# A change to a kernel

A Trainium2 kernel in raw Bass. Each change is traced through the code before it is run; then its result is given, and at the end why.

## The inputs

From the reference program:

~~~python
kernel_name = 'mk_decoder_preln_d1_seqx_r4_f1fa40'
~~~

The reference program's inputs, by name, type and shape:

~~~text
x: float32 [8, 256, 512]
ctx_2048: float32 [8, 256, 512]
mask_Bx1x2048_fk1: float32 [8, 1, 512]
L0_attn_W_qkv: float32 [8192, 512]
L0_attn_W_z: float32 [4096, 512]
L0_attn_W_b: float32 [32, 512]
L0_attn_W_a: float32 [32, 512]
L0_attn_conv_w: float32 [8192, 1, 4]
L0_attn_dt_bias: float32 [32]
L0_attn_A_log: float32 [32]
L0_attn_norm_w: float32 [128]
L0_attn_W_out: float32 [512, 4096]
L0_xattn_Wq: float32 [256, 256]
L0_xattn_bq: float32 [256]
L0_xattn_Wk: float32 [256, 256]
L0_xattn_bk: float32 [256]
L0_xattn_Wv: float32 [256, 256]
L0_xattn_bv: float32 [256]
L0_ffn_W1: float32 [2048, 512]
L0_ffn_W2: float32 [512, 2048]
L0_ffn_W3: float32 [2048, 512]
~~~

## The kernel

This version passes the check below. Parts that the changes do not touch are left out, as marked.

~~~python
from contextlib import ExitStack
import numpy as np
import concourse.bass as bass
from concourse import mybir
F32 = mybir.dt.float32
F32R = mybir.dt.float32r
F16 = mybir.dt.float16
ALU = mybir.AluOpType
ACT = mybir.ActivationFunctionType
AX_X = mybir.AxisListType.X
P = 128
BATCH, SEQ, HID = 8, 256, 512
TILES = BATCH * SEQ // P
TOK = BATCH * SEQ
KT = HID // P
HK, PV, TAPS = 16, 2, 4
NV = HK * PV
CHUNKS = 2 + 2 * PV
WIN = 512
NSEC = TOK // WIN
PIECES = CHUNKS + PV
# ... lines 22 to 29 left out
HC = HID // (2 * BATCH)
# ... lines 31 to 37 left out
class Event:
    def __init__(self, sem, per_round):
        self.sem, self.n = sem, per_round
    def wait(self, eng, rnd, idx):
        if isinstance(rnd, Section):
            eng.wait_ge(self.sem, rnd.head * (NSEC * self.n) + (rnd.k * self.n + idx + 1))
        else:
            eng.wait_ge(self.sem, rnd * self.n + (idx + 1))
    def wait_before(self, eng, rnd):
# ... lines 47 to 49 left out
        elif not isinstance(rnd, int) or rnd > 0:
# ... lines 51 to 62 left out
def layernorm_transposed(nc, tag, x_all, cols, xh, xl, prefetch=None):
    with ExitStack() as ctx:
# ... lines 65 to 80 left out
        if prefetch is not None:
# ... lines 82 to 85 left out
        def _(dve):
# ... lines 87 to 102 left out
            def lower_parts(r):
                for u in range(4):
                    i = r * 4 + u
                    dve.wait_ge(hi_done, i + 1)
                    dve.tensor_tensor(xl[:, :, bass.ds(i * P, P)],
                                      bank[u][:, :].rearrange("p (k t) -> p k t", k=KT),
                                      xh[:, :, bass.ds(i * P, P)].bitcast(F32), ALU.subtract).then_inc(lo_done, 1)
# ... lines 110 to 115 left out
        def _(act):
# ... lines 117 to 121 left out
            for i in range(TILES):
                act.wait_ge(turned, i + 1)
                act.activation(xh[:, :, bass.ds(i * P, P)],
                               bank[i % 4][:, :].rearrange("p (k t) -> p k t", k=KT), ACT.Copy).then_inc(hi_done, 1)
        @block.tensor
        def _(pe):
            def four(r):
                for u in range(4):
# ... lines 130 to 133 left out
                    for k in range(KT):
# ... lines 135 to 139 left out
def gates(nc, xh, xl, wab_d, gate_const, cols, beta, decay_rows):
    with ExitStack() as ctx:
        m = Memory(nc, ctx)
        w = m.sb("wab", [P, KT, 2 * NV])
        wh = m.sb("wab_hi", [P, KT, 2 * NV], F32R)
        wl = m.sb("wab_lo", [P, KT, 2 * NV], F32R)
# ... lines 146 to 168 left out
        def _(pe):
            pe.wait_ge(split, 2)
            for w in range(NSEC):
# ... lines 172 to 174 left out
                for k in range(KT):
                    for a, b in ((wh, xh), (wl, xh), (wh, xl)):
                        mm = pe.matmul(wide[w % 2][0:2 * NV, :], a[:, k, :], b[:, k, w * WIN:(w + 1) * WIN],
                                       start=(n == 0), stop=(n == 3 * KT - 1))
                        n += 1
                mm.then_inc(product, 1)
            for i in range(TILES):
                pe.wait_ge(taken, i * P // WIN + 1)
# ... lines 183 to 186 left out
            for i in range(TILES):
                j = i * P // WIN
                pe.transpose((wide + bank)[j][0:NV, (i * P) % WIN:(i * P) % WIN + P], decay[:, i, :], cols["ident"])\
# ... lines 190 to 214 left out
        def _(act):
            act.preload_act_table_set(LOG_EXP)
            for w in range(NSEC):
                act.wait_ge(product, w + 1)
                act.activation(gt[:, w * WIN:(w + 1) * WIN], wide[w % 2][0:2 * NV, :], ACT.Copy).then_inc(taken, 1)
# ... lines 220 to 229 left out
            act.activation(sp[:, :, :], sp[:, :, :], ACT.Ln, bias=cols["one"]).then_inc(astep, 1)
            for w in range(NSEC):
                act.wait_ge(rows_turned, (w + 1) * WIN // P)
                act.activation(gt[0:NV, w * WIN:(w + 1) * WIN], (wide + bank)[w][0:NV, :], ACT.Exp).then_inc(rows_done, 1)
def delta_net(nc, y_all, xh, xl, w_d, conv_w, cols, lmask, half_mask, beta, decay_rows):
    with ExitStack() as ctx:
        m = Memory(nc, ctx)
        NM = 2 * PV
        WIDE = 5
        WC = KT * P
        KEY, QUERY, VALUE, GATE = 0, 1, 2, 2 + PV
        w_raw = m.sb("w_raw", [P, RING, WC])
        w_hi = m.sb("w_hi", [P, CHUNKS, WC], F32R)
        w_lo = m.sb("w_lo", [P, CHUNKS, WC], F32R)
        wo_hi = m.sb("wo_hi", [P, PV, HID], F32R)
        wo_lo = m.sb("wo_lo", [P, PV, HID], F32R)
        cin = [m.sb(f"conv_in{i}", [P, 2, SEQ + TAPS - 1]) for i in range(2)]
        cv = [m.sb(f"conv_{n}", [P, WIN]) for n in ("k", "q", "v0", "v1")]
        ez = [m.sb(f"exp_z{p}", [P, WIN]) for p in range(PV)]
        sz = [m.sb(f"silu_z{p}", [P, WIN]) for p in range(PV)]
        ksq = m.sb("square", [P, WIN])
        krn = m.sb("rnorm", [P, WIN])
        kn = m.sb("k_normed", [P, WIN])
        v_t = m.sb("v_tok", [P, 2, NM * P])
        v_r = m.sb("rhs_rounded", [P, NM * P], F32R)
        tu0 = m.sb("t_and_u0", [P, 2 * NM * P], F16)
        beta_diag = m.sb("beta_diag", [P, NM, TRI + 2])
        dec = m.sb("decays", [P, NM, TRI + 2])
        a_t = m.sb("a_t", [P, NM, TRI])
        b_t = m.sb("b_t", [P, NM, TRI])
        a_n = m.sb("i_minus_a", [P, 2, NM * P], F16)
        ez16 = [e[:, :].bitcast(F16) for e in ez]
        W = NM * P
        H = W // 2
        pair = [tu0[:, :], ez16[1][:, 0:2 * W]]
        t_i, u_i = [x[:, 0:W] for x in pair], [x[:, W:2 * W] for x in pair]
        x_l = [[m.sb(f"x_l{c}_{lv}", [P, W], F16) for lv in range(1, LEVELS)] for c in range(2)]
        u_f = m.sb("u_final", [P, 2, NM * P], F32R)
        d0 = m.sb("delta_first", [P, NM * P], F32R)
        res = m.sb("residual", [P, NM * P], F32R)
        beta_s = m.sb("beta_section", [P, 4, PV])
        conv_t = m.sb("conv_w_section", [P, GATE * TAPS])
        delta = [v_t[:, c, :] for c in range(2)]
        g_hi, g_lo = [u_f[:, p, :] for p in range(PV)], [d0, res]
        osq = [ksq, kn]
        gat = [krn, ksq]
        pj = [m.ps(f"pj{i}") for i in range(2)]
        xp = [m.ps(f"xp{i}") for i in range(2)]
        tp, up = m.ps("tp"), m.ps("up")
        ms = [m.ps(f"ms{i}") for i in range(2)]
        tu_bank = (tp, ms[1])
        kq_bank, sum_bank = (ms[0], ms[1], up, ms[0]), (tp, ms[1])
        E = {}
        for name, n in dict(
                pj=4, cin=4, c3=4, cv=12, pz=2, ez=2, zc=2, e1=2, lz=2, rz=2, sz=2,
                beta_s=1, bd=8, conv_t=1,
                ksq=1, kssp=1, kss=1, kln=1, krn=1, kn=1, kq=4, dec=4,
                vt=2, vc=2, vr=1, at=4, bt=4, an=2, u0=2, t0=2,
                xp=2 * LEVELS - 2, xm=2 * (WIDE - 1), xa=6, tu=2 * LEVELS - 2, tc=2 * LEVELS - 2, uc=2,
                d0p=2, d0=2, rd0=2, rp=2, res=2, dp2=2, delta=2, cp=1, rhs1=1, rhs1r=1,
                op=2, osq=2, oss=2, oln=2, ors=2, g1=2, g2=2, ghi=2, glo=2, y=4, yadd=4).items():
            E[name] = m.event("e_" + name, n)
        w_loaded = [m.event(f"w_loaded{i}", 16 * PIECES // RING) for i in range(RING)]
        w_rounded, w_split = m.event("w_rounded", PIECES), m.event("w_split", PIECES)
        pads, ones_set = m.sem("pads"), m.sem("ones_set")
        rows_in = m.event("decay_rows_in", 32)
        ident, ident16, ones = cols["ident"], cols["ident16"], cols["ones"]
        block = ctx.enter_context(nc.Block())
        def by_mat(ap):
            return ap.rearrange("p (m t) -> p m t", m=NM)
        def mat(q):
            return slice(q * P, (q + 1) * P)
        def slot(q):
            return q % PV * 2 + q // PV
        def half(q):
            return slice(q * (P // 2), (q + 1) * (P // 2))
        def runs(ap, lv, odd=0):
            b = 1 << lv
            return ap.rearrange("p (n r) -> p n r", r=2 * b)[:, :, odd * b:(odd + 1) * b]
        def half_pair(c, lv):
# ... lines 310 to 317 stand in the diff
                    if j >= 2:
                        E["c3"].wait(pe, t, j - 2)
                elif j < VALUE:
                    E["vc"].wait(pe, s, j)
                elif j < GATE:
# ... lines 323 to 335 stand in the diff
            E["bt"].wait_before(pe, t)
            pe.matmul(ms[0][:, :], ones, ksq[:, :], start=True, stop=True).then_inc(E["kssp"].sem, 1)
        def pe_kq(pe, t, i):
            if i == 0:
                E["kn"].wait(pe, t, 0)
            if i == 2:
                E["cv"].wait(pe, t, QUERY * 3 + 2)
            if i == 3:
                E["at"].wait(pe, t, 1)
            bank, right, o = kq_bank[i], (kn, cv[QUERY])[i // 2], (i % 2) * SEQ
            pe.matmul(bank[:, 0:SEQ], kn[:, o:o + P], right[:, o:o + SEQ], start=True, stop=False,
                      skip_group_check=True)
            pe.matmul(bank[:, SEQ:TRI], kn[:, o + P:o + SEQ], right[:, o + P:o + SEQ], start=False, stop=True,
                      skip_group_check=True).then_inc(E["kq"].sem, 1)
        def pe_values(pe, s, c):
            if c == 0:
                E["cv"].wait(pe, s, (VALUE + PV - 1) * 3 + 2)
            E["zc"].wait_before(pe, s)
            for q in range(NM):
                o = (q // PV) * SEQ + c * P
                mm = pe.transpose(pj[c][:, mat(q)], cv[VALUE + q % PV][:, o:o + P], ident)
            mm.then_inc(E["vt"].sem, 1)
        def pe_out_norms(pe, s, p, more):
            E["osq"].wait(pe, s, p)
# ... lines 360 to 381 stand in the diff
                E["oln"].wait(pe, s + -1, c)
            for q in range(NM):
                mm = pe.matmul(tu_bank[c][:, mat(q)], u_i[c][:, mat(q)], ident16, start=(q == 0),
                               stop=(q == NM - 1), skip_group_check=True)
            mm.then_inc(E["t0"].sem, 1)
        def pe_x(pe, s, lv, c, after_out):
            E["tc"].wait(pe, s, 2 * (lv - 1) + c)
            if lv == 1 and after_out:
                E["g1"].wait(pe, s + -1, c)
            for q in range(NM):
                mm = pe.matmul(xp[c][:, half(q)], a_n[:, c, mat(q)], runs(t_i[c][:, mat(q)], lv),
                               start=(q == 0), stop=(q == NM - 1), skip_group_check=True)
            mm.then_inc(E["xp"].sem, 1)
        def pe_tu(pe, s, lv, c):
            if lv < WIDE:
                E["xm"].wait(pe, s, 2 * (lv - 1) + c)
            else:
                E["xa"].wait(pe, s, 2 * c + 1 if lv == WIDE else 4 + c)
            x = x_l[c][lv - 1]
            if lv < LEVELS - 1:
                for q in range(NM):
                    pe.matmul(tu_bank[c][:, half(q)], u_i[c][:, mat(q)], runs(x[:, mat(q)], lv), start=(q == 0),
                              stop=False, skip_group_check=True)
                for q in range(NM):
                    mm = pe.matmul(tu_bank[c][:, half(NM + q)], x[:, mat(q)], runs(u_i[c][:, mat(q)], lv, 1),
                                   start=False, stop=(q == NM - 1), skip_group_check=True)
            else:
                for q in range(NM):
                    mm = pe.matmul(tu_bank[c][:, mat(q)], x[:, mat(q)], u_i[c][:, mat(q)], start=(q == 0),
                                   stop=(q == NM - 1), skip_group_check=True)
            mm.then_inc(E["tu"].sem, 1)
        def pe_group(pe, bank, left, right, event):
            for q in range(NM):
                mm = pe.matmul(bank[:, mat(q)], left(q), right[:, mat(q)], start=(q == 0), stop=(q == NM - 1),
# ... lines 416 to 426 stand in the diff
                pe_out_norms(pe, s + -1, 0, True)
                pe_out_norms(pe, s + -1, 1, True)
            proj(KEY, 0)
# ... lines 430 to 461 stand in the diff
            if nxt:
                pe_kq(pe, s + 1, 0)
                pe_kq(pe, s + 1, 1)
            E["rhs1r"].wait(pe, s, 0)
            pe_group(pe, xp[0], lambda q: u_f[:, 1, mat(q)], v_r, "d0p")
            proj(GATE + 1, 0)
            E["d0"].wait(pe, s, 1)
            pe_group(pe, xp[1], lambda q: a_t[:, q, SEQ:TRI], d0[:, :].bitcast(F32), "rp")
            proj(GATE + 1, 1)
            E["res"].wait(pe, s, 1)
            pe_group(pe, tp, lambda q: u_f[:, 1, mat(q)], res, "dp2")
            if nxt:
                pe_kq(pe, s + 1, 2)
                pe_kq(pe, s + 1, 3)
            E["delta"].wait(pe, s, 1)
            E["bt"].wait(pe, s, 3)
            for p in range(PV):
                for bl in range(2):
                    q = bl * PV + p
                    o = bl * SEQ
                    pe.matmul(xp[p][:, o:o + SEQ], delta[0][:, mat(q)], b_t[:, q, 0:SEQ],
                              start=(bl == 0), stop=False, skip_group_check=True)
                    mm = pe.matmul(xp[p][:, o + P:o + SEQ], delta[1][:, mat(q)],
                                   b_t[:, q, SEQ:TRI], start=False, stop=True, skip_group_check=True)
                mm.then_inc(E["op"].sem, 1)
# ... lines 487 to 494 stand in the diff
                pe_kq(pe, first, i)
        def pe_epilogue(pe, s, hk):
            for p in range(PV):
                pe_out_norms(pe, s, p, False)
            for i in range(4):
                pe_y(pe, s, hk, i, ("zc", s, 0))
        def act_conv(act, t, j):
            E["pj"].wait(act, t, j)
            if j < 2:
                E["cv"].wait_before(act, t)
            else:
                E["cv"].wait(act, t, (j - 2) * 3 + 2)
            (E["kq"], E["kq"], E["vt"], E["vt"])[j].wait_before(act, t)
            E["conv_t"].wait(act, t, 0)
            act.activation(cin[j % 2][:, :, TAPS - 1:],
                           pj[j % 2][:, :].rearrange("p (b t) -> p b t", b=2), ACT.Copy)\
               .then_inc(E["cin"].sem, 1)
            act.activation(cv[j][:, :], pj[j % 2][:, :], ACT.Copy,
                           scale=conv_t[:, j * TAPS + TAPS - 1:(j + 1) * TAPS])\
               .then_inc(E["c3"].sem, 1)
        def act_gate(act, s, p):
            E["pz"].wait(act, s, p)
            E["sz"].wait_before(act, s)
            act.activation(ez[p][:, :], pj[p][:, :], ACT.Exp, scale=-1.0).then_inc(E["ez"].sem, 1)
            E["g2"].wait_before(act, s)
            act.activation(sz[p][:, :], pj[p][:, :], ACT.Copy).then_inc(E["zc"].sem, 1)
        def act_sigmoid(act, s, p):
            E["e1"].wait(act, s, p)
            act.activation(ez[p][:, :], ez[p][:, :], ACT.Ln).then_inc(E["lz"].sem, 1)
            E["lz"].wait(act, s, p)
            act.activation(ez[p][:, :], ez[p][:, :], ACT.Exp, scale=-1.0).then_inc(E["rz"].sem, 1)
        def act_square(act, t, s):
            E["cv"].wait(act, t, KEY * 3 + 2)
            if s is not None:
                E["glo"].wait_before(act, s)
            act.activation(ksq[:, :], cv[KEY][:, :], ACT.Square).then_inc(E["ksq"].sem, 1)
        def act_norms(act, t):
            E["kss"].wait(act, t, 0)
            act.activation(krn[:, :], krn[:, :], ACT.Ln, scale=SS_SCALE).then_inc(E["kln"].sem, 1)
            E["kln"].wait(act, t, 0)
            act.activation(krn[:, :], krn[:, :], ACT.Exp, scale=-0.5, bias=cols["half_ln_scale"])\
               .then_inc(E["krn"].sem, 1)
        def act_out_norms(act, s, p):
            E["oss"].wait(act, s, p)
            act.activation(gat[p][:, :], sum_bank[p][:, :], ACT.Ln, scale=1.0 / P, bias=cols["rms_eps"])\
               .then_inc(E["oln"].sem, 1)
            E["oln"].wait(act, s, p)
            act.activation(gat[p][:, :], gat[p][:, :], ACT.Exp, scale=-0.5).then_inc(E["ors"].sem, 1)
        def act_out_squares(act, s):
            for p in range(PV):
                E["op"].wait(act, s, p)
                act.activation(osq[p][:, :], xp[p][:, :], ACT.Square).then_inc(E["osq"].sem, 1)
        def act_round_gated(act, s, p):
            E["g2"].wait(act, s, p)
            act.activation(g_hi[p][:, :], gat[p][:, :], ACT.Copy).then_inc(E["ghi"].sem, 1)
        def act_section(act, s, bp, hk, prev, nxt, first, more):
            if prev:
                act_out_squares(act, s + -1)
            for c in range(2):
                E["vt"].wait(act, s, c)
                act.activation(v_t[:, c, :], pj[c][:, :], ACT.Copy).then_inc(E["vc"].sem, 1)
            for p in range(PV):
                if prev:
                    act_out_norms(act, s + -1, p)
            for c in range(2):
                E["t0"].wait(act, s, c)
                if c == 1:
                    E["sz"].wait_before(act, s)
                act.activation(t_i[c], tu_bank[c][:, :], ACT.Copy).then_inc(E["tc"].sem, 1)
            if nxt:
                act_conv(act, s + 1, KEY)
            for lv in range(1, LEVELS):
                if lv >= WIDE:
                    for c in range(2):
                        act_x(act, s, lv, c)
                for c in range(2):
                    E["tu"].wait(act, s, 2 * (lv - 1) + c)
                    if lv < LEVELS - 1:
                        act.activation(half_pair(c, lv),
                                       tu_bank[c][:, :].rearrange("p (a n i) -> p a n i", a=2, i=1 << lv), ACT.Copy)\
# ... lines 575 to 577 left out
                if lv in (1, 2, 3) and nxt:
                    act_conv(act, s + 1, QUERY + lv - 1)
                if lv == 1 and prev:
                    for p in range(PV):
                        act_round_gated(act, s + -1, p)
                if lv == 4:
                    E["vc"].wait(act, s, 0)
                    act.activation(v_r[:, :], v_t[:, 0, :], ACT.Copy).then_inc(E["vr"].sem, 1)
                    if bp == 2 and more:
                        for j in (VALUE, VALUE + 1):
                            E["pj"].wait(act, s + 1, j)
                            act_weights(act, hk + 1, j)
                    if bp == 0 and not first:
                        for j in (GATE, GATE + 1):
                            E["pz"].wait(act, s + -1, j - GATE)
                            act_weights(act, hk, j)
                if lv == 3 and bp == 2 and more:
                    for j in (KEY, QUERY):
                        E["pj"].wait(act, s + 1, j)
                        act_weights(act, hk + 1, j)
                if lv == 1 and bp == 1 and not first:
# ... lines 599 to 601 left out
                if lv == 5 and nxt:
# ... lines 603 to 605 left out
            if nxt:
# ... lines 607 to 610 left out
            if nxt:
# ... lines 612 to 615 left out
            if nxt:
# ... lines 617 to 620 left out
        def piece(j):
            return (w_hi[:, j, :], w_lo[:, j, :]) if j < CHUNKS else (wo_hi[:, j - CHUNKS, :], wo_lo[:, j - CHUNKS, :])
        def act_weights(act, hk_w, j):
            w_loaded[j % RING].wait(act, hk_w, 16 * (j // RING) + 15)
            act.activation(piece(j)[0], w_raw[:, j % RING, :], ACT.Copy).then_inc(w_rounded.sem, 1)
        def dve_weights(dve, hk_w, j):
            w_rounded.wait(dve, hk_w, j)
            hi, lo = piece(j)
            dve.tensor_tensor(lo, w_raw[:, j % RING, :], hi.bitcast(F32), ALU.subtract).then_inc(w_split.sem, 1)
# ... lines 630 to 637 left out
        def act_beta(act, t, q):
# ... lines 639 to 641 left out
            for c in range(2):
                o = c * (SEQ + 1) + 1
                act.activation(beta_diag[:, slot(q), o:o + P], ident, ACT.Copy,
                               scale=beta_s[:, 2 * (q // PV) + c, q % PV:q % PV + 1]).then_inc(E["bd"].sem, 1)
        def act_prologue(act):
            first = Section(0, 0)
            act.wait_ge(pads, 5)
            for q in range(NM):
                act_beta(act, first, q)
            for j in range(RING):
                act_weights(act, 0, j)
            for j in range(GATE):
                act_conv(act, first, j)
            for j in range(RING, PIECES):
                act_weights(act, 0, j)
            act_square(act, first, None)
            act_norms(act, first)
        def act_epilogue(act, s, hk):
            act_out_squares(act, s)
            for p in range(PV):
                act_out_norms(act, s, p)
            for p in range(PV):
                act_round_gated(act, s, p)
        def dve_beta(dve, s, bp, hk):
            E["bd"].wait_before(dve, s)
            dve.tensor_scalar(beta_s[:, :, :], beta[:, 4 * bp:4 * bp + 4, bass.ds(hk * PV, PV)], 1.0, None, ALU.mult)\
               .then_inc(E["beta_s"].sem, 1)
        def dve_conv_weights(dve, t, hk):
            E["cv"].wait_before(dve, t)
            E["c3"].wait_before(dve, t)
            dve.tensor_scalar(conv_t[:, :], conv_w[:, bass.ds(hk * (GATE * TAPS), GATE * TAPS)], 1.0, None, ALU.mult)\
               .then_inc(E["conv_t"].sem, 1)
        def dve_conv(dve, t, j, between=()):
            for tap in (2, 1, 0):
                if tap == 2:
                    E["conv_t"].wait(dve, t, 0)
                    E["cin"].wait(dve, t, j)
                    E["c3"].wait(dve, t, j)
# ... lines 680 to 702 left out
        def dve_table(dve, t, b, c, out, kq, done, after):
            E["kq"].wait(dve, t, kq)
            E["dec"].wait(dve, t, b * PV + PV - 1)
            sl = (slice(0, SEQ), slice(SEQ, TRI))[c]
            o = c + after
            dve.tensor_tensor(out[:, b * PV:(b + 1) * PV, sl], dec[:, b:NM:2, sl.start + o:sl.stop + o],
                              kq_bank[kq][:, sl].unsqueeze(1).to_broadcast([P, PV, sl.stop - sl.start]), ALU.mult)\
# ... lines 710 to 712 left out
        def dve_b(dve, s, prev):
            if prev:
                E["op"].wait(dve, s + -1, PV - 1)
# ... lines 716 to 718 left out
        def dve_gated_rest(dve, s, p):
            E["ghi"].wait(dve, s, p)
            dve.tensor_tensor(g_lo[p][:, :], gat[p][:, :], g_hi[p][:, :].bitcast(F32), ALU.subtract)\
# ... lines 722 to 735 left out
        def dve_gated(dve, s):
            for p in range(PV):
# ... lines 738 to 740 left out
            for p in range(PV):
# ... lines 742 to 744 left out
        def dve_y(dve, s, bp, i):
            E["y"].wait(dve, s, i)
            E["yadd"].wait_before(dve, s)
            dve.tensor_tensor(y_all[:, 4 * bp + i, :], y_all[:, 4 * bp + i, :], pj[i % 2][:, :],
                              ALU.add).then_inc(E["yadd"].sem, 1)
# ... lines 750 to 759 left out
        def dve_section(dve, s, bp, hk, prev, nxt, first, more):
            t, nhk, nbp = s + 1, (nxt or (0, 0))[0], (nxt or (0, 0))[1]
            dve_inverse(dve, s)
            dve_b(dve, s, prev)
            if prev:
                dve_gated(dve, s + -1)
            if nxt:
                dve_conv_weights(dve, t, nhk)
                dve_beta(dve, t, nbp, nhk)
            for lv in range(1, LEVELS):
                if lv in (5, 6) and prev:
                    dve_y(dve, s + -1, prev[1], 2 * lv - 9)
# ... lines 772 to 778 left out
                if lv in (2, 3) and prev:
                    dve_gated_rest(dve, s + -1, lv - 2)
                if lv in (2, 3) and bp == 1 and not first:
                    dve_weights(dve, hk, CHUNKS + lv - 2)
                if lv == 4 and prev:
                    dve_y(dve, s + -1, prev[1], 0)
                if lv < 5 and nxt:
                    dve_conv(dve, t, lv - 1)
                if lv == 4 and bp == 2 and more:
                    dve_weights(dve, hk + 1, KEY)
                    dve_weights(dve, hk + 1, QUERY)
                if lv == 5 and prev:
                    dve_y(dve, s + -1, prev[1], 2)
                if lv == 5 and bp == 0 and not first:
                    dve_weights(dve, hk, GATE)
                    dve_weights(dve, hk, GATE + 1)
                if lv == 5 and bp == 2 and more:
                    dve_weights(dve, hk + 1, VALUE)
                    dve_weights(dve, hk + 1, VALUE + 1)
            dve_rest(dve, s, 0)
            if nxt:
                dve_norm_guard(dve, t)
            dve_residual(dve, s, 0)
            if nxt:
# ... lines 803 to 805 left out
            if nxt:
# ... lines 807 to 811 left out
            if nxt:
# ... lines 813 to 815 left out
            if nxt:
                dve_a(dve, t, 0, 0)
            dve_residual(dve, s, 1)
            if nxt:
# ... lines 820 to 824 left out
            if nxt:
# ... lines 826 to 828 left out
        def dve_prologue(dve):
            first = Section(0, 0)
            dve.wait_ge(pads, 4)
            dve.wait_ge(ones_set, 2 * (LEVELS - 1))
            dve_conv_weights(dve, first, 0)
            dve_beta(dve, first, 0, 0)
            for j in range(RING):
                dve_weights(dve, 0, j)
            for j in range(GATE):
                dve_conv(dve, first, j)
            for j in range(RING, PIECES):
                dve_weights(dve, 0, j)
            dve_norm_guard(dve, first)
            dve_normed(dve, first)
            for q in range(NM):
                dve_decays(dve, first, q)
            for b in range(2):
                for c in range(2):
                    dve_a(dve, first, b, c)
        def dve_epilogue(dve, s, hk):
            dve_gated(dve, s)
            for p in range(PV):
# ... lines 851 to 853 left out
        def run(eng, prologue, section, epilogue):
            def head(hk, first, last):
                for bp in range(NSEC):
                    prev = (hk, bp - 1) if bp else None if first else (hk - 1, NSEC - 1)
                    nxt = (hk, bp + 1) if bp < NSEC - 1 else None if last else (hk + 1, 0)
                    section(eng, Section(hk, bp), bp, hk, prev, nxt, first, not last)
# ... lines 860 to 863 left out
        def load_weights(sp, hk, pieces):
            for j in pieces:
                if j >= RING:
                    w_split.wait(sp, hk, j - RING)
                elif hk:
                    w_split.wait(sp, hk - 1, j + PIECES - RING)
                sp.dma_start(w_raw[:, j % RING, :], w_d[hk, j]).then_inc(w_loaded[j % RING].sem, 16)
        def load_decays(sp, hk, bp):
            if hk or bp:
                E["at"].wait(sp, hk * NSEC + bp - 1, 3)
                E["bt"].wait(sp, hk * NSEC + bp - 1, 3)
            else:
                sp.wait_ge(pads, 4)
            rows = decay_rows[bp, hk * PV:(hk + 1) * PV, :].rearrange("p (b t) -> (p b) t", b=2).unsqueeze(0)
# ... lines 878 to 880 left out
        def _(sp):
# ... lines 882 to 884 left out
            for hk in range(HK):
                for bp in range(1, NSEC):
                    load_decays(sp, hk, bp)
# ... lines 888 to 895 left out
        def _(pool):
# ... lines 897 to 903 left out
            for hk in range(HK):
                for bp in range(NSEC):
                    s = hk * NSEC + bp
                    for p in range(PV):
# ... lines 908 to 943 left out
HH = XH // 2
# ... lines 945 to 950 left out
def cross_attention(nc, x_all, cols, a, down_parts):
    with ExitStack() as ctx:
# ... lines 953 to 977 left out
        half = m.sb("x_half", [P, 2])
        RP = 8
# ... lines 980 to 998 left out
        E = {n: m.event("x_" + n, k) for n, k in dict(
            tn=2, src=32, mb=16, mr4=16, mbq=1, mval=2, mhi=2, mhs=2, mst=2,
            pq=1, pk=1, pv=1, full=2, hi=2, lo=2, vsb=1, vz=2, st0=16 * 10, st1=16 * 10,
# ... lines 1002 to 1012 left out
        def _(sp):
            for dst, key in ((wq[:, :, :], "x_wq"), (wk[:, :, :], "x_wk"), (wv[:, :, :], "x_wv"),
                             (bqk[:, :, :], "x_bqk"), (bv[:, :], "x_bv"), (sel[:, :], "x_sel"),
                             (mcol[:, :, :], "mask_col"), (half[:, :], "x_half")):
# ... lines 1017 to 1022 left out
            def load(b, first):
                if not first:
# ... lines 1025 to 1032 left out
            def parts(u, f, side):
                E["hi"].wait(sp, u, side)
                sp.dma_start(parts_d[f, side, 0], qk_hi[side][:, :].bitcast(F32)).then_inc(E["sw"].sem, 16)
                E["lo"].wait(sp, u, side)
                sp.dma_start(parts_d[f, side, 1], qk_lo[side][:, :].bitcast(F32)).then_inc(E["sw"].sem, 16)
            def stack(u, f, e, before):
                if before is not None:
                    E["s2"].wait(sp, before, 16 * e + 15)
                elif u:
# ... lines 1042 to 1044 left out
                for r in range(4):
                    for side, dst in ((0, qs[f]), (1, ks[f])):
                        part = (r >> 1) if side == 0 else (r & 1)
                        sp.dma_start(dst[r * XD:(r + 1) * XD, e:HH:2, :].bitcast(F32),
                                     parts_d[f, side, part].rearrange("(j e d) t -> e d j t", e=2, d=XD)[e])\
                            .then_inc(done.sem, 16)
            def stack_masks(b, f, e):
                done = E["st0"] if e == 0 else E["st1"]
                E["mst"].wait(sp, b, 1)
                for side, dst in ((0, qs[f]), (1, ks[f])):
                    sp.dma_start(dst[R_MASK:R_MASK + 4, e:HH:2, :].bitcast(F32),
                                 mst[:, side, :].bitcast(F32).unsqueeze(1).to_broadcast([4, QD, HID]))\
# ... lines 1057 to 1065 left out
            def start():
                load_mask(0)
                load(0, True)
                for side in range(2):
                    parts(0, 0, side)
# ... lines 1071 to 1073 left out
                for side in range(2):
                    parts(1, 1, side)
# ... lines 1076 to 1100 left out
        def pe_queries(pe, u, b, f):
# ... lines 1102 to 1106 left out
            for k in range(2):
                mm = pe.matmul(pb[:, :], wq[:, k, f * P:(f + 1) * P], tn[:, k, :], start=(k == 0), stop=(k == 1))
            mm.then_inc(E["pq"].sem, 1)
        def pe_keys(pe, u, b, f):
            E["full"].wait(pe, u, 0)
            E["src"].wait(pe, b, 31)
            for k in range(2):
                mm = pe.matmul(pb[:, :], wk[:, k, f * P:(f + 1) * P], src[:, k, :], start=(k == 0), stop=(k == 1))
            mm.then_inc(E["pk"].sem, 1)
        def pe_down_weights(pe, u, b, f, has1, has2):
# ... lines 1117 to 1120 left out
            elif has1:
# ... lines 1122 to 1126 left out
        def pe_source_values(pe, f, keys_before):
# ... lines 1128 to 1132 left out
            for st in range(4):
                for k in range(2):
                    mm = pe.matmul(pb[:, st * P:(st + 1) * P], src[:, k, st * P:(st + 1) * P],
                                   wv[:, k, f * P:(f + 1) * P], start=(st == 0 and k == 0),
                                   stop=(st == 3 and k == 1), skip_group_check=True)
            mm.then_inc(E["pv"].sem, 1)
        def pe_pass1(pe, u, f, n):
            if n == 0:
                E["st0"].wait(pe, u, 16 * 10 - 1)
            elif n == 16:
# ... lines 1143 to 1170 left out
        def pe_values(pe, u, f, k):
# ... lines 1172 to 1177 left out
            for j in range(QD):
                mm = pe.matmul(av[e][32 * j:32 * j + 32, :], vz[f][:, st, 2 * j + e, :], pt[:, (4 * k + j) % RP, :],
                               start=(st == 0), stop=(st == 3))
            mm.then_inc(E["av"].sem, 1)
        def pe_denominators(pe, u, t):
            if t == 0:
                E["oc"].wait(pe, u, 1)
            for e in range(2):
                c = 16 * (1 - e)
                mm = pe.matmul(turn[:, 2 * P + t * HH + e:2 * P + (t + 1) * HH:2], nb[e][:, t * P:(t + 1) * P],
                               cols["ident"][:, c:P:32], start=(t == 0 and e == 0), stop=(t == 3 and e == 1),
                               skip_group_check=True)
            if t == 3:
                mm.then_inc(E["dt"].sem, 1)
        def pe_spread(pe, u, t):
            if t == 0:
                E["rt"].wait(pe, u, 0)
            mm = pe.matmul(pb[:, t * P:(t + 1) * P], rt[:, t, :, :].rearrange("p h d -> p (h d)"), cols["ident"],
                           start=(t == 0), stop=(t == 3), skip_group_check=True)
            if t == 3:
                mm.then_inc(E["rx"].sem, 1)
# ... lines 1199 to 1212 left out
        def pe_unit(pe, u, b, f, has1, has2):
            for n in range(STEPS):
# ... lines 1215 to 1218 left out
                elif has1:
# ... lines 1220 to 1223 left out
                elif n % 4 == 1 and not is_first(u):
# ... lines 1225 to 1235 left out
                elif n in (11, 19, 27) and has1:
# ... lines 1237 to 1255 left out
        def act_part(act, u, i):
            E["full"].wait(act, u, i)
            E["sw"].wait_before(act, u)
            act.activation(qk_hi[i][:, :], qk_full[i][:, :], ACT.Copy).then_inc(E["hi"].sem, 1)
# ... lines 1260 to 1299 left out
        def act_unit(act, u, b, f, has1, has2):
            for n in range(STEPS):
# ... lines 1302 to 1308 left out
                elif n in (0, 4) and not is_first(u):
# ... lines 1310 to 1317 left out
                elif n == 3:
                    act_max(act, u, 3)
                elif n == 5:
                    act_max_out(act, u, 3)
                elif n == 12:
                    act_max_in(act, u, f, 3)
                elif n in (11, 19, 27) and has1:
                    act_max(act, u + 1, n // 8 - 1)
                elif n in (13, 21, 29) and has1:
                    act_max_out(act, u + 1, n // 8 - 1)
                elif n in (20, 28) and has1:
# ... lines 1329 to 1340 left out
        def dve_target(dve, b, first):
            if not first:
# ... lines 1343 to 1351 left out
        def dve_masked(dve, u, b, f, i):
            E[("pq", "pk")[i]].wait(dve, u, 0)
            E["lo"].wait_before(dve, u)
# ... lines 1355 to 1364 left out
        def dve_maximum(dve, u, n):
# ... lines 1366 to 1369 left out
            elif i == 0 and not is_first(u):
# ... lines 1371 to 1395 left out
        def dve_unit(dve, u, b, f, has1, has2):
            for n in range(STEPS):
# ... lines 1398 to 1400 left out
                elif has1:
# ... lines 1402 to 1404 left out
                elif n in (12, 20, 28) and has1:
# ... lines 1406 to 1423 left out
        def pool_mask(pool, b, first):
            E["mr4"].wait(pool, b, 15)
            if not first:
# ... lines 1427 to 1441 left out
        def pool_rest(pool, u, i):
            E["hi"].wait(pool, u, i)
            E["sw"].wait_before(pool, u)
            pool.tensor_tensor(qk_lo[i][:, :], qk_full[i][:, :], qk_hi[i][:, :].bitcast(F32), ALU.subtract)\
                .then_inc(E["lo"].sem, 1)
        def pool_values(pool, u, b, f, before):
            E["vsb"].wait(pool, u, 0)
            if before is not None:
# ... lines 1450 to 1456 left out
        def pool_mix(pool, u):
            E["oc"].wait(pool, u, 1)
            E["o"].wait_before(pool, u)
            pool.tensor_scalar(nm[:, :], nb[0][:, :], half[:, 0:1], None, ALU.mult).then_inc(E["mix"].sem, 1)
            E["x"].wait_before(pool, u)
            pool.tensor_scalar(rd[:, :], nb[1][:, :], half[:, 1:2], None, ALU.mult).then_inc(E["mix"].sem, 1)
# ... lines 1463 to 1522 left out
FG = 4
def feed_forward(nc, x_all, xh, xl, wd_hi, wd_lo, wd_in, load_down, a):
    with ExitStack() as ctx:
        m = Memory(nc, ctx)
        NW = TOK // WIN
        raw = m.sb("f_raw", [P, 2, KT * P])
        w_hi = m.sb("f_w_hi", [P, FG, 2, KT * P], F32R)
        w_lo = m.sb("f_w_lo", [P, FG, 2, KT * P], F32R)
        sg = m.sb("f_silu", [P, WIN])
        hid = sg
        h_hi = [m.sb(f"f_hid_hi{i}", [P, WIN], F32R) for i in range(2)]
        h_lo = [m.sb(f"f_hid_lo{i}", [P, WIN], F32R) for i in range(2)]
        gp, lp = [m.ps(f"f_gate{i}") for i in range(2)], [m.ps(f"f_lin{i}") for i in range(2)]
        acc = [m.ps(f"f_acc{i}") for i in range(4)]
        E = {n: m.event("f_" + n, k) for n, k in dict(gp=FG, lp=FG, sg=FG, hid=FG, hhi=FG, hlo=FG, down=FG,
                                                      out=4).items()}
# ... lines 1539 to 1543 left out
        def _(sp):
            def load(g, first):
                for j in range(2 * FG):
                    if j >= 2:
                        w_split.wait(sp, g, 2 * (j - 2) + 1)
                    elif not first:
# ... lines 1550 to 1557 left out
        def _(pool):
            def split(g, first):
                for j in range(2 * FG):
                    w_loaded[j % 2].wait(pool, g, 16 * (j // 2) + 15)
                    if not first:
                        E["lp"].wait(pool, g * NW - 1, j // 2)
                    hi, lo = w_hi[:, j // 2, j % 2, :], w_lo[:, j // 2, j % 2, :]
                    pool.tensor_copy(hi, raw[:, j % 2, :]).then_inc(w_split.sem, 1)
                    w_split.wait(pool, g, 2 * j)
                    pool.tensor_tensor(lo, raw[:, j % 2, :], hi.bitcast(F32), ALU.subtract).then_inc(w_split.sem, 1)
# ... lines 1568 to 1570 left out
        def pe_up(pe, g, r, w, c):
# ... lines 1572 to 1577 left out
            for j, bank in ((0, gp), (1, lp)):
                n = 0
                for k in range(KT):
                    for p, q in ((w_hi, xh), (w_hi, xl), (w_lo, xh)):
                        mm = pe.matmul(bank[c % 2][:, :], p[:, c, j, k * P:(k + 1) * P],
                                       q[:, k, w * WIN:(w + 1) * WIN], start=(n == 0), stop=(n == 3 * KT - 1))
                        n += 1
                mm.then_inc(E["gp" if j == 0 else "lp"].sem, 1)
        def pe_down(pe, g, r, c):
# ... lines 1587 to 1590 left out
            for t in range(4):
                n = 0
                for p, q in ((h_hi, wd_hi), (h_hi, wd_lo), (h_lo, wd_hi)):
                    mm = pe.matmul(acc[t][:, :].rearrange("p (u j) -> p u j", j=HC),
# ... lines 1595 to 1597 left out
            mm.then_inc(E["down"].sem, 1)
        @block.tensor
        def _(pe):
            def group(g, last):
                for w in range(NW):
                    r = g * NW + w
                    for c in range(FG):
                        if c < FG - 1:
                            pe_up(pe, g, r, w, c + 1)
                        elif w < NW - 1:
                            pe_up(pe, g, r + 1, w + 1, 0)
                        elif not last:
# ... lines 1610 to 1655 left out
def build(nc, a):
    with ExitStack() as ctx:
# ... lines 1658 to 1665 left out
        with ExitStack() as attn:
# ... lines 1667 to 1669 left out
            xh = ma.sb("xh", [P, KT, TOK], F32R)
            xl = ma.sb("xl", [P, KT, TOK], F32R)
            beta = ma.sb("beta", [P, TILES, NV])
            conv_w = ma.sb("conv_w", [P, HK * 4 * TAPS])
            decay_rows = nc.dram_tensor("decay_by_head", [NSEC, NV, WIN], F32).ap()
# ... lines 1675 to 1677 left out
            with ExitStack() as c0:
# ... lines 1679 to 1694 left out
                def _(dve):
# ... lines 1696 to 1703 left out
                    for lv in range(1, LEVELS):
                        half = lmask32[:, lv, :].rearrange("p (b r) -> p b r", r=2 << lv)[:, :, 0:1 << lv]
                        dve.tensor_copy(half_mask[:, lv - 1, :].rearrange("p (b i) -> p b i", i=1 << lv), half)\
                           .then_inc(made, 1)
                    dve.wait_ge(made, 6 + LEVELS)
            with nc.cleanup_on_exit():
                layernorm_transposed(nc, "ln1_", y_all, cols, xh, xl)
            with nc.cleanup_on_exit():
                gates(nc, xh, xl, a["w_ab"], gate_const, cols, beta, decay_rows)
            delta_net(nc, y_all, xh, xl, a["w_in"], conv_w, cols, lmask, half_mask,
# ... lines 1714 to 1716 left out
        with ExitStack() as ffn:
# ... lines 1718 to 1729 left out
            xh = mf.sb("fxh", [P, KT, TOK], F32R)
            xl = mf.sb("fxl", [P, KT, TOK], F32R)
            with ExitStack():
                layernorm_transposed(nc, "ln3_", y_all, cols, xh, xl, prefetch)
            feed_forward(nc, y_all, xh, xl, wd_hi, wd_lo, wd_in, load_down, a)
# ... lines 1735 to 1743 left out
def host_layout(i):
# ... lines 1745 to 1755 left out
    parts = [wq[nk:2 * nk].reshape(HK, 1, P, HID), wq[:nk].reshape(HK, 1, P, HID),
             wq[2 * nk:].reshape(HK, PV, P, HID), i["L0_attn_W_z"].reshape(HK, PV, P, HID)]
    w = np.concatenate(parts, 1).reshape(HK, CHUNKS, P, KT, P)
    w_in = np.ascontiguousarray(w.transpose(0, 1, 4, 3, 2)).reshape(HK, CHUNKS, P, KT * P)
    cw = i["L0_attn_conv_w"].reshape(-1, TAPS)
    cparts = [cw[nk:2 * nk].reshape(HK, 1, P, TAPS), cw[:nk].reshape(HK, 1, P, TAPS),
              cw[2 * nk:].reshape(HK, PV, P, TAPS)]
    conv = np.concatenate(cparts, 1).transpose(2, 0, 1, 3).reshape(P, HK * 4 * TAPS)
    w_out = i["L0_attn_W_out"].reshape(HID, HK, PV, P).transpose(1, 2, 3, 0)
    w_in = np.concatenate([w_in, w_out], 1)
    w_ab = np.concatenate([i["L0_attn_W_b"], i["L0_attn_W_a"]], 0).reshape(2 * NV, KT, P).transpose(2, 1, 0)
# ... lines 1767 to 1777 left out
    w13 = np.stack([i["L0_ffn_W1"], i["L0_ffn_W3"]]).reshape(2, FC, P, KT, P).transpose(1, 0, 4, 3, 2)
    d["f_w13"] = w13.reshape(2 * FC, P, KT * P)
# ... lines 1780 to 1798 left out
~~~

## The check

Each version is built for the chip and then run in the instruction-level simulator with its race detector on. The run must end, and the outputs must be finite and agree with the reference within bounds. A version can fail by a data race, a semaphore race, a deadlock, NaN or inf, wrong values, a read of memory that it has not written, or a refusal by the build. The simulator fills memory that was never written with NaN and refuses most reads of bytes that still belong to an earlier tile.

## Change 1, to the kernel above

~~~diff
--- before.py
+++ after.py
@@ -310,8 +310,8 @@
             b, at = 1 << lv, pair[c]
             return bass.AP(tensor=at.tensor, offset=at.offset,
                            ap=[list(at.ap[0]), [W + b, 2], [2 * b, H // b], [1, b]])
-        def pe_project(pe, t, bp, j, hk_w, s, half):
-            if half == 0:
+        def pe_project(pe, t, bp, j, hk_w, s, lo, hi):
+            if lo == 0:
                 if bp == 0:
                     w_split.wait(pe, hk_w, j)
                 if s is None:
@@ -323,13 +323,12 @@
                     E["c3"].wait(pe, t, j - 2)
                 elif not s.is_first():
                     E["yadd"].wait(pe, s + -1, j - 2)
-            n = 2 * 3 * half
-            for k in (2 * half, 2 * half + 1):
-                for a, b in ((w_hi, xh), (w_hi, xl), (w_lo, xh)):
-                    mm = pe.matmul(pj[j % 2][:, :], a[:, j, k * P:(k + 1) * P],
-                                   b[:, k, bp * WIN:(bp + 1) * WIN], start=(n == 0), stop=(n == 3 * KT - 1))
-                    n += 1
-            if half == 1:
+            for n in range(lo, hi):
+                k = n // 3
+                a, b = ((w_hi, xh), (w_hi, xl), (w_lo, xh))[n % 3]
+                mm = pe.matmul(pj[j % 2][:, :], a[:, j, k * P:(k + 1) * P],
+                               b[:, k, bp * WIN:(bp + 1) * WIN], start=(n == 0), stop=(n == 3 * KT - 1))
+            if hi == 3 * KT:
                 mm.then_inc(E["pj" if j < GATE else "pz"].sem, 1)
         def pe_norms(pe, t):
             E["ksq"].wait(pe, t, 0)
@@ -360,22 +359,23 @@
             if more:
                 E["at"].wait(pe, s + 1, 3)
             pe.matmul(sum_bank[p][:, :], ones, osq[p][:, :], start=True, stop=True).then_inc(E["oss"].sem, 1)
-        def pe_y(pe, s, hk, i, bank_read):
-            if i == 0:
+        def pe_y(pe, s, hk, i, bank_read, lo=0, hi=3 * PV):
+            if i == 0 and lo == 0:
                 E["ghi"].wait(pe, s, 1)
                 E["glo"].wait(pe, s, 1)
                 w_split.wait(pe, hk, PIECES - 1)
-            if i < 2:
-                E[bank_read[0]].wait(pe, bank_read[1], bank_read[2] + i)
-            else:
-                E["yadd"].wait(pe, s, i - 2)
-            n = 0
-            for p in range(PV):
-                for a, b in ((g_hi, wo_hi), (g_hi, wo_lo), (g_lo, wo_hi)):
-                    mm = pe.matmul(pj[i % 2][:, :], a[p][:, i * P:(i + 1) * P], b[:, p, :], start=(n == 0),
-                                   stop=(n == 3 * PV - 1))
-                    n += 1
-            mm.then_inc(E["y"].sem, 1)
+            if lo == 0:
+                if i < 2:
+                    E[bank_read[0]].wait(pe, bank_read[1], bank_read[2] + i)
+                else:
+                    E["yadd"].wait(pe, s, i - 2)
+            for n in range(lo, hi):
+                p = n // 3
+                a, b = ((g_hi, wo_hi), (g_hi, wo_lo), (g_lo, wo_hi))[n % 3]
+                mm = pe.matmul(pj[i % 2][:, :], a[p][:, i * P:(i + 1) * P], b[:, p, :], start=(n == 0),
+                               stop=(n == 3 * PV - 1))
+            if hi == 3 * PV:
+                mm.then_inc(E["y"].sem, 1)
         def pe_first(pe, s, c, after_out):
             E["u0"].wait(pe, s, c)
             if after_out:
@@ -416,11 +416,35 @@
                                skip_group_check=True)
             mm.then_inc(E[event].sem, 1)
         def pe_section(pe, s, bp, hk, prev, nxt, first, more):
-            def proj(j, half):
+            def proj(j, half=None, lo=0, hi=3 * KT):
+                if half is not None:
+                    lo, hi = 3 * KT // 2 * half, 3 * KT // 2 * (half + 1)
                 if j >= GATE:
-                    pe_project(pe, s, bp, j, hk, s, half)
+                    pe_project(pe, s, bp, j, hk, s, lo, hi)
                 elif nxt:
-                    pe_project(pe, s + 1, nxt[1], j, nxt[0], s, half)
+                    pe_project(pe, s + 1, nxt[1], j, nxt[0], s, lo, hi)
+            def out(i, lo, hi):
+                if prev:
+                    pe_y(pe, s + -1, prev[0], i, ("c3", s + 1, VALUE) if nxt else ("vc", s, 0), lo, hi)
+            def fill(lv, side):
+                if lv in (1, 2):
+                    proj(lv, side)
+                elif lv == 3:
+                    proj(VALUE + 1, lo=6 * side, hi=6 + 5 * side)
+                elif (lv, side) == (4, 0):
+                    proj(VALUE + 1, lo=11)
+                    out(0, 0, 6)
+                elif (lv, side) == (4, 1):
+                    out(1, 0, 4)
+                elif (lv, side) == (5, 0):
+                    out(1, 4, 6)
+                    out(2, 0, 2)
+                elif (lv, side) == (5, 1):
+                    out(2, 2, 6)
+                elif (lv, side) == (6, 0):
+                    out(3, 0, 6)
+                elif nxt:
+                    pe_norms(pe, s + 1)
             pe_values(pe, s, 0)
             pe_values(pe, s, 1)
             if prev:
@@ -430,32 +454,23 @@
             pe_first(pe, s, 0, prev)
             pe_first(pe, s, 1, prev)
             proj(KEY, 1)
-            gap = {1: (lambda: proj(QUERY, 0), lambda: proj(QUERY, 1)),
-                   2: (lambda: proj(VALUE, 0), lambda: proj(VALUE, 1)),
-                   3: (lambda: proj(VALUE + 1, 0), lambda: proj(VALUE + 1, 1))}
-            if prev:
-                for i in range(2):
-                    gap[4 + i] = tuple(lambda k=2 * i + k: pe_y(pe, s + -1, prev[0], k, ("c3", s + 1, VALUE) if nxt else
-                                                          ("vc", s, 0)) for k in range(2))
             for lv in range(1, LEVELS):
-                a, b = gap.get(lv, (lambda: None,) * 2)
                 pe_x(pe, s, lv, 0, prev)
                 pe_x(pe, s, lv, 1, prev)
-                a()
+                fill(lv, 0)
                 pe_tu(pe, s, lv, 0)
                 pe_tu(pe, s, lv, 1)
-                b()
+                fill(lv, 1)
             E["uc"].wait(pe, s, 0)
             E["vr"].wait(pe, s, 0)
             pe_group(pe, xp[0], lambda q: u_f[:, 0, mat(q)], v_r, "d0p")
-            if nxt:
-                pe_norms(pe, s + 1)
+            proj(GATE, lo=0, hi=4)
             E["d0"].wait(pe, s, 0)
             pe_group(pe, xp[1], lambda q: a_t[:, q, 0:P], d0[:, :].bitcast(F32), "rp")
-            proj(GATE, 0)
+            proj(GATE, lo=4, hi=8)
             E["res"].wait(pe, s, 0)
             pe_group(pe, tp, lambda q: u_f[:, 0, mat(q)], res, "dp2")
-            proj(GATE, 1)
+            proj(GATE, lo=8)
             E["delta"].wait(pe, s, 0)
             pe_group(pe, up, lambda q: a_t[:, q, P:SEQ], delta[0], "cp")
             E["uc"].wait(pe, s, 1)
@@ -487,8 +502,7 @@
         def pe_prologue(pe):
             first = Section(0, 0)
             for j in range(GATE):
-                for half in range(2):
-                    pe_project(pe, first, 0, j, 0, None, half)
+                pe_project(pe, first, 0, j, 0, None, 0, 3 * KT)
             pe_norms(pe, first)
             E["kss"].wait(pe, first, 0)
             for i in range(4):
~~~

### Trace

Step 1, the hunks in order.
- Hunk 1: `pe_project` takes `lo, hi` instead of `half`. The entry waits hang on `lo == 0`.
- Hunk 2: its loop runs `for n in range(lo, hi)`, with `k = n // 3` and the pair from `n % 3`. `pj`/`pz` rise only at `hi == 3 * KT`. It touches bank `pj[j % 2]`.
- Hunk 3: `pe_y` can be cut in the same way. It touches `pj[i % 2]`, `g_hi`, `g_lo`, `wo_hi`, `wo_lo` and event `y`.
- Hunk 4: `out` and `fill` are new in `pe_section`.
- Hunk 5: `gap` is gone, `fill(lv, 0/1)` takes its place, `pe_norms` moves ahead of the `uc` wait, and `GATE` is cut 4/4/4.
- Hunk 6: the prologue makes one call per `j`.

Step 2, projection arithmetic. KT = 512/128 = 4, so 3*KT = 12. With `half`, `3 * KT // 2 * half` gives 0..6 and 6..12. At n=0, k=0 and (w_hi, xh); at n=5, k=1 and (w_lo, xh); at n=11, k=3 and (w_lo, xh). The old order was the same. `start` falls at n=0 and `stop` at n=11. VALUE+1 gets 0..6 at (3,0), 6..11 at (3,1) and 11..12 at (4,0). GATE gets 0..4, 4..8 and 8..12. Each n runs once and each event rises once.

Step 3, output arithmetic, 3*PV = 6. y0 is 0..6 at (4,0). y1 is 0..4 at (4,1) and 4..6 at (5,0). y2 is 0..2 at (5,0) and 2..6 at (5,1). y3 is 0..6 at (6,0). The order y0 to y3 holds, so the counts of `y` keep their meaning. `xm=2*(WIDE-1)` and `xa=6`, with indices 2c+1 at lv 5 and 4+c after it, give LEVELS = 7. Level 6 therefore exists, and (6,1) falls to the last branch, `pe_norms`.

Step 4: does anything else write a bank whose group is left open? VALUE+1 is open in `pj[1]` across `pe_tu(3)` and `pe_x(4)`, which write tp, ms[1], xp[0] and xp[1]. y1 is open in `pj[1]` across `pe_x(5)` and `pe_tu(4)` is already behind it. y2 is open in `pj[0]` across `pe_tu(5)`. GATE is open in `pj[0]` across groups in xp[1] and tp. The Trainium skill's PSUM page says that a first matmul clears bits only in its own bank and quadrants. No second group starts in the bank that stays open.

Step 5: is each pj bank free when its next group starts?
- y0 on `pj[0]` waits `c3(s+1, 2)`, the second ACT read of the VALUE projection.
- y1 on `pj[1]` waits `c3(s+1, 3)` at (4,1). That read needs `pj` index 3, raised at (4,0), earlier on PE.
- y2 waits `yadd(s-1, 0)` and y3 waits `yadd(s-1, 1)`, both under `lo == 0`.
- GATE waits `yadd(s-1, 2)` at its n=0, now just after `d0p`; the next pieces need no wait of their own.
- In the very first section GATE has no such wait. ACT's VALUE read stands in lv 2 ahead of its `tc` of lv 3, and PE waited for that `tc` in `pe_x(4)`. The VALUE+1 read stands in lv 3 before the lv 4 `tc`, awaited in `pe_x(5)`.
- With `nxt` absent, y0 and y1 wait `vc(s, 0)` and `vc(s, 1)`.

These close in every section type.

Step 6: does the late tail of VALUE+1 make a cycle? ACT in lv 3 waits `tu`, copies, raises `tc` indices 6 and 7, then runs `act_conv(s+1, 3)`, which waits `pj` index 3. PE issues that tail after `pe_x(4)`, which needs only `tc` indices 6 and 7. The conv also waits `cv` index 5, DVE's lv 2 work, and the earlier `vt`. So ACT is released. For bp == 2, KEY/QUERY weights follow in lv 3, and `E["pj"].wait(act, s + 1, j)` guards VALUE and VALUE+1 in lv 4, so w_hi[3] is not overwritten before n=10 has read it. DVE writes w_lo only after `w_rounded`.

Step 7: DVE and the outputs. DVE lv 3 makes `glo` index 1; PE's out(0) at (4,0) waits for it. DVE lv 4 waits y0, done before `pe_tu(4)`, whichever side of the hidden multiply it stands on. DVE at the start of lv 5 waits y1, finished at (5,0) after `pe_x(5)`, which needs `tc` from ACT's lv 4. ACT's lv 4 needs `tu(4)`, whose `xm` comes from DVE's lv 4. Nothing there needs DVE's lv 5. DVE then waits y2, ready at (5,1), where `pe_tu(5)` needs only `xa`; `act_x` is called by ACT, though its body is left out. DVE at the start of lv 6 waits y3 at (6,0); PE's y3 needs `yadd` index 1, from the start of DVE lv 5. No cycle forms.

Step 8: y3 runs one level later, so are its operands overwritten? `g_hi` is `u_f[:, p, :]` and `g_lo` is `[d0, res]`. `u_f` is rewritten for `uc` in section s, in the last level. ACT's lv 6 begins with `E["tu"].wait(act, s, 10 + c)`, and y3 at (6,0) precedes `pe_tu(6)` on PE. The skill's TensorE page states that MATMULs start and complete in program order, so the `tu` count covers y3. `d0` and `res` come from results of `d0p` and `rp`, later on PE. `wo_hi` and `wo_lo` of the old head are replaced in bp 1, lv 1 to 3; y3 of the old head ended in bp 0. The overlap asked about does not arise.

Step 9: `pe_norms(s+1)` at (6,1) writes ms[0] and reads `ksq`. ms[0] also holds kq 0 and kq 3 of section s. `E["bt"].wait_before(pe, t)` waits for all `bt` of s, the readers of kq 3, and `pe_kq` i=3 waited `at(t, 1)` before. tu_bank is tp and ms[1], so level 6 is elsewhere. `ksq` is written by `act_square`, awaited by `E["ksq"].wait(pe, t, 0)`. Its printed waits are `cv` index 2, from DVE lv 1, and `glo` of s-1, from DVE lv 3.

Step 10: could that wait hang, now that `d0p` stands behind it? Only if ACT placed `act_square` behind something that needs `d0p`. The call is in left-out lines, either 603 to 605 (`lv == 5 and nxt`) or after the loop. ACT's lv 6 needs only `tu(6)`, issued before (6,1). `act_norms` needs `kss`, which DVE makes after `dve_rest(dve, s, 0)`, and the square must precede it. No printed line puts a `d0p` dependency ahead of the square, but the place itself is unseen.

Step 11: the next reader of that bank. `dve_norm_guard` keeps its DVE position, and `pe_kq(s+1, 0)` waits `kn`, which follows the norms, so ms[0] is not rewritten too early. `krn` as gat[0] was finished with at `dve_gated_rest`. Prologue calls run 0..12 with the same waits as the two halves, and the epilogue uses the defaults 0..6.

Step 12, weighing. Counts, banks and waits all agree. The riskiest new access is y3's read of `u_f` one level later, closed by `tu` index 10 being raised after it on PE. The remaining doubt is the unseen place of `act_square`. The forecast is a pass.

Verdict before the run: it passes the check (chance of passing: 90 in 100).

### Result

The version passed the check. It also gave the right result on a Trainium2 chip.

## Why change 1 passed

A near version failed with a data race:

~~~text
RaceCondition: Single-core race (core 0)
WRITE(u_final) without proper synchronization with prior op READ(u_final) which is PE instruction #695, but this WRITE is only synchronized with PE instructions through #694.
Prior Instruction I-10409 :  PE Matmult out=[dt.float32@pj1_set:[[512, 128], [1, 512]]] in=[dt.float32r@wo_lo_set+512:[[1024, 128], [1, 512]], dt.float32r@u_final_set+896:[[1024, 128], [1, 128]]] start_tensor_calc=False stop_tensor_calc=False tile_size=(128, 128) tile_position=(0, 0) 
[cut]
~~~

From that version to this one:

~~~diff
--- before.py
+++ after.py
@@ -443,7 +443,7 @@
                     out(2, 2, 6)
                 elif (lv, side) == (6, 0):
-                    out(3, 0, 4)
-                else:
-                    out(3, 4, 6)
+                    out(3, 0, 6)
+                elif nxt:
+                    pe_norms(pe, s + 1)
             pe_values(pe, s, 0)
             pe_values(pe, s, 1)
@@ -465,12 +465,11 @@
             E["vr"].wait(pe, s, 0)
             pe_group(pe, xp[0], lambda q: u_f[:, 0, mat(q)], v_r, "d0p")
-            if nxt:
-                pe_norms(pe, s + 1)
+            proj(GATE, lo=0, hi=4)
             E["d0"].wait(pe, s, 0)
             pe_group(pe, xp[1], lambda q: a_t[:, q, 0:P], d0[:, :].bitcast(F32), "rp")
-            proj(GATE, 0)
+            proj(GATE, lo=4, hi=8)
             E["res"].wait(pe, s, 0)
             pe_group(pe, tp, lambda q: u_f[:, 0, mat(q)], res, "dp2")
-            proj(GATE, 1)
+            proj(GATE, lo=8)
             E["delta"].wait(pe, s, 0)
             pe_group(pe, up, lambda q: a_t[:, q, P:SEQ], delta[0], "cp")
~~~

The most fragile place is y3, the last output product of section s-1. It reads `g_hi`, which is `u_f[:, p, :]`, while section s is preparing to overwrite `u_f`. `out(3, 0, 6)` stands in `fill(6, 0)`, ahead of both `pe_tu` calls of level 6. ACT in level 6 waits `E["tu"].wait(act, s, 2 * (lv - 1) + c)`, indices 10 and 11. The TensorE page says that matmuls complete in program order, so those counts cover all six y3 matmuls.

The near version left `out(3, 4, 6)` to `fill(6, 1)`, behind `pe_tu`. The message names that read: `wo_lo_set+512` is p=1, and `u_final_set+896` is 512 + 3·128, so p=1, i=3, which is n=4. It is PE #695, while the write was ordered only through #694, likely the last matmul of `pe_tu(pe, s, 6, 1)`, whose count releases the write. The writer is likely ACT's `uc` copy; its lines are left out and the message does not name it.

The deciding rule comes from code and message: a semaphore orders only the PE work up to the matmul that raises it. In this version y3 is whole before that point.

The trace in hindsight. The forecast was right. Step 8 decided it, by placing y3 before the `tu` counts. Two statements are false. Step 8 says "ACT's lv 6 begins with" the `tu` wait; `if lv >= WIDE` puts two `act_x` calls first. Step 10 says "ACT's lv 6 needs only `tu(6)`"; it also runs `act_x`, whose body is left out. `xp` of level 6 is raised before `fill(6, 1)`, so neither changes the conclusion. Step 8's writer of `u_f` and step 10's place of `act_square` rested on left-out lines. The pass settles that moving `pe_norms` ahead of `d0p` does not hang.

To carry over. When matmuls that read a buffer are cut up and spread over later gaps, check that every piece still precedes the matmul whose semaphore count releases the next writer of that buffer.
